# A change to a kernel

A Trainium2 kernel in raw Bass. Each change is traced through the code before it is run; then its result is given, and at the end why.

## The inputs

From the reference program:

~~~python
kernel_name = 'mk_prb_d1_jaxref_r4_01e920'
_drawn_inputs = setup_inputs
def setup_inputs(seed: int=0):
    np.random.seed(seed)
    _w = jnp.asarray
    def _L0_attn_setup():
        import jax, jax.numpy as jnp
        import numpy as np
        B, N, C = (2, 512, 256)
        H = 16
        D = C // H
        key = jax.random.key(seed)
        ks = jax.random.split(key, 5)
        s = 0.02
        return {'x': jax.random.normal(ks[0], (B, N, C), dtype=jnp.float32), 'qkv_w': jax.random.normal(ks[1], (C, 3 * C), dtype=jnp.float32) * s, 'qkv_b': jax.random.normal(ks[2], (3 * C,), dtype=jnp.float32) * s, 'proj_w': jax.random.normal(ks[3], (C, C), dtype=jnp.float32) * s, 'proj_b': jax.random.normal(ks[4], (C,), dtype=jnp.float32) * s}
    _L0_attn_in = _L0_attn_setup()
    def _L0_ffn_setup():
        import jax, jax.numpy as jnp
        import numpy as np
        DIM = 256
        HIDDEN = 768
        SCALE = 1.0 / 127.0
        def _dequant(w_int, dtype):
            return w_int.astype(dtype) * jnp.asarray(SCALE, dtype)
        key = jax.random.key(seed)
        k_x, k_g, k_u, k_d = jax.random.split(key, 4)
        x = jax.random.normal(k_x, (4, 512, DIM), dtype=jnp.float32)
        w_gate = jax.random.randint(k_g, (HIDDEN, DIM), -127, 128, dtype=jnp.int32)
        w_up = jax.random.randint(k_u, (HIDDEN, DIM), -127, 128, dtype=jnp.int32)
        w_down = jax.random.randint(k_d, (DIM, HIDDEN), -127, 128, dtype=jnp.int32)
        return {'x': x, 'w_gate': w_gate, 'w_up': w_up, 'w_down': w_down}
    _L0_ffn_in = _L0_ffn_setup()
    _d = {'L0_attn_x': _L0_attn_in['x'], 'L0_attn_qkv_w': _L0_attn_in['qkv_w'], 'L0_attn_qkv_b': _L0_attn_in['qkv_b'], 'L0_attn_proj_w': _L0_attn_in['proj_w'], 'L0_attn_proj_b': _L0_attn_in['proj_b'], 'L0_ffn_w_gate': _L0_ffn_in['w_gate'], 'L0_ffn_w_up': _L0_ffn_in['w_up'], 'L0_ffn_w_down': _L0_ffn_in['w_down']}
    _x0 = _d['L0_attn_x']
    _d['L0_attn_x'] = jax.random.normal(jax.random.fold_in(jax.random.key(seed), 1), (8, 512, 256), dtype=_x0.dtype)
    del _x0
    return _d
def setup_inputs(seed=0):
    import zlib
    import numpy as np
    out = dict(_drawn_inputs(seed))
    spreads = {}
    factors = {'L0_attn_qkv_w': 64.0,
     'L0_attn_qkv_b': 64.0,
     'L0_attn_proj_w': 64.0,
     'L0_attn_proj_b': 64.0}
    for name, (base, spread) in spreads.items():
        noise = np.random.default_rng([zlib.crc32(name.encode()), seed]).standard_normal(out[name].shape)
        drawn = base * np.exp(spread * noise) if base else spread * noise
        out[name] = jnp.asarray(drawn.astype(out[name].dtype))
    for name, factor in factors.items():
        out[name] = (out[name] * factor).astype(out[name].dtype)
    return out
~~~

## The kernel

This version passes the check below. Parts that the changes do not touch are left out, as marked.

~~~python
from contextlib import ExitStack
import concourse.bass as bass
from concourse import mybir
F32 = mybir.dt.float32
F32R = mybir.dt.float32r
I32 = mybir.dt.int32
ALU = mybir.AluOpType
ACT = mybir.ActivationFunctionType
AX_X = mybir.AxisListType.X
P = 128
ROWS = 8
TOK = 512
NT = TOK // P
C = 256
KC = C // P
HEADS = 16
HD = C // HEADS
HG = 4
NG = HEADS // HG
PAIRS = HEADS // 2
HID = 768
KH = HID // P
STEPS = NG * NT
LEAD = 6
SCALE = float(HD) ** -0.5
QUANT = 1.0 / 127.0
EPS = 1e-5
HALF = 64
STACK = 3 * HD
WITH_MAX = STACK + 2
CHUNK_BANKS = 3
WARM_UP = 8
SPREADS = 2
STACK_LOADS = 8
HIGH_AT = (0, 1)
BUSY_AFTER_LAST = 6
STEADY = [
    (0, 0, "up", 4, 0, (2,)), (0, 0, "gate", 4, 0, (0,)),
    (1, 0, "v", 1, 0, (1, 2)),
    (2, 0, "up", 5, 0, (1,)), (2, 0, "gate", 5, 0, (0,)), (2, 1, "max", 1, 0, (2,)),
    (3, 0, "xn", 0, 1, (1,)), (3, 0, "xn", 1, 1, (2,)),
    (4, 0, "proj", 0, -1, (0, 1)),
    (5, 0, "q", 0, 1, (2, 1)),
    (6, 0, "k", 0, 1, (0, 2)), (6, 1, "max", 2, 0, (1,)),
    (7, 0, "proj", 1, -1, (0, 1)),
    (8, 0, "q", 1, 1, (2,)), (8, 0, "k", 1, 1, (0,)),
    (9, 0, "down", 0, 0, (1, 2)),
    (10, 0, "down", 1, 0, (0, 1)), (10, 1, "max", 3, 0, (2,)),
    (11, 0, "up", 0, 1, (1,)), (11, 0, "gate", 0, 1, (0,)),
    (12, 0, "up", 1, 1, (2,)), (12, 0, "gate", 1, 1, (1,)),
    (13, 0, "up", 2, 1, (0,)), (13, 0, "gate", 2, 1, (2,)),
    (14, 0, "up", 3, 1, (1,)), (14, 0, "gate", 3, 1, (0,)), (14, 1, "max", 0, 1, (2,)),
    (15, 0, "v", 0, 1, (2, 1)),
]
ENDS = {"proj": (6, 0), "up": (0, 1)}
PART_TERMS = 6
TOGETHER = {("up", i): ("gate", i) for i in range(KH)} | {("q", 1): ("k", 1)}
IN_PARTS = (("v", 0), ("v", 1), ("q", 0), ("k", 0))
WPREP = ("wgate", "wup", "wdown")
FIRST_IN_ORDER = [
    (0, 0, "xn", 0, 1), (0, 0, "xn", 1, 1), (1, 0, "q", 0, 1), (1, 2, "k", 0, 1),
    (2, 0, "wgate", 0, 1), (2, 0, "wgate", 1, 1), (2, 0, "wgate", 2, 1),
    (3, 0, "wup", 0, 1), (3, 0, "wup", 1, 1), (3, 0, "wup", 2, 1),
    (4, 0, "wdown", 0, 1), (4, 0, "wdown", 1, 1), (4, 0, "wdown", 2, 1),
    (5, 0, "q", 1, 1), (6, 0, "k", 1, 1),
    (7, 0, "gate", 0, 1), (7, 2, "up", 0, 1),
    (10, 2, "gate", 1, 1), (11, 2, "up", 1, 1),
    (12, 2, "gate", 2, 1), (13, 2, "up", 2, 1), (13, 2, "max", 0, 1),
    (14, 2, "gate", 3, 1),
    (15, 0, "up", 3, 1), (15, 2, "v", 0, 1),
]
FIRST = [c + ((n % CHUNK_BANKS,),) for n, c in enumerate(FIRST_IN_ORDER)]
def any_chunk(like, kind, i):
    return True
def is_max(like, kind, i):
    return kind == "max"
def in_parts(like, kind, i):
    return like >= 0 and (kind, i) in IN_PARTS
def freed_by_act(like, kind, i):
    return kind in ("v", "up") or like >= 0 and kind in ("xn", "q", "k")
def freed_by_dve(like, kind, i):
    return in_parts(like, kind, i) or kind != "max" and not freed_by_act(like, kind, i)
def first_on_act(like, kind, i):
    return kind == "gate" or like == -1 and kind in ("xn", "q", "k") + WPREP
SPLITS = (("xn", 0), ("xn", 1), ("q", 0), ("k", 0), ("q", 1), ("k", 1))
WHOLE_AT = {item: n % 2 for n, item in enumerate(SPLITS)}
SQUARES_AFTER = ("gate", 1)
DECISION_AFTER = ("max", 0)
STATS_AT = ((5, 1), (6, 1), (7, 1), (10, 1))
AVERAGE_AT = (10, 2)
RESID_AT = ((8, 0), (9, 2))
ROW1_STATS_AT = ((4, 2), (5, 1), (5, 2), (6, 1))
ROW1_AVERAGE_AT = (7, 2)
HIGH_DELAY = 5
SLOTS = 3
LEAVE, INVERT, DIVIDE, RETURN, HIGH, LOW = 1, 2, 2, 4, 5, 5
class Row:
    def __init__(self, at, like):
        self.at, self.like = at, like
    def has(self, offset):
        return 0 <= self.like + offset < ROWS
def chunks_of(like):
    if like < 0:
        return FIRST
    return [c for c in STEADY if 0 <= like + c[4] < ROWS and not (like == ROWS and c[2] == "proj")]
def rows_of(engine, step):
    step(Row(-1, -1))
    step(Row(0, 0))
    with engine.Fori(1, ROWS - 2) as b:
        step(Row(b, 1))
    step(Row(ROWS - 2, ROWS - 2))
    step(Row(ROWS - 1, ROWS - 1))
    step(Row(ROWS, ROWS))
def count(row, which, chunk=None, kind=None, index=None):
    like = row.like
    mine = chunks_of(like)
    if chunk is None:
        (chunk,) = [c for c in mine if c[2:4] == (kind, index)]
    total = sum(which(r, *c[2:4]) for r in range(-1, like) for c in chunks_of(r))
    total += sum(which(like, *c[2:4]) for c in mine[:mine.index(chunk) + 1])
    return total + sum(which(0, *c[2:4]) for c in STEADY) * (row.at - like)
def chunk_named(like, kind, index):
    (chunk,) = [c for c in chunks_of(like) if c[2:4] == (kind, index)]
    return chunk
def count_all(like, which):
    return sum(which(r, *c[2:4]) for r in range(-1, like + 1) for c in chunks_of(r))
def products_of(like):
    return [c for c in chunks_of(like) if like >= 0 and c[2] not in ("max", "xn") and c[2:4] not in TOGETHER.values()]
def halved_of(like):
    return [c for c in products_of(like) if not in_parts(like, *c[2:4])]
def halved_up_to(row, chunk):
    before = sum(len(halved_of(r)) for r in range(row.like)) + halved_of(row.like).index(chunk) + 1
    return before + len(halved_of(1)) * (row.at - row.like)
# ... lines 134 to 144 left out
def build(nc, x, qkv_w, qkv_b, proj_w, proj_b, w_gate, w_up, w_down, out):
    x_rows = x.rearrange("b (t p) c -> b p t c", p=P)
    out_rows = out.rearrange("b (t p) c -> b p t c", p=P)
    q_spread = nc.dram_tensor("q_spread", [C, 2, TOK], F32, kind="Internal").ap()
    k_spread = nc.dram_tensor("k_spread", [C, 2, TOK], F32, kind="Internal").ap()
    with ExitStack() as ctx:
        def sb(name, shape, dt=F32):
            return ctx.enter_context(nc.sbuf_tensor(name, shape, dt))
        def ps(name, shape):
            return ctx.enter_context(nc.psum_tensor(name, shape, F32))
        def sem(name):
            return ctx.enter_context(nc.semaphore(name))
# ... lines 157 to 268 left out
        def left_at(row, step, slot, delay, groups=range(NG)):
            if row.like == ROWS:
                return None
            at = SLOTS * step + slot - delay
            for g in groups:
                for back in (0, 1):
                    r = Row(row.at - back, row.like - back)
                    if r.has(0) and SLOTS * (NT * (g + 1) - STEPS * back) == at:
                        return r, g
            return None
        def bank_of(chunk):
            banks = chunk[5]
            if len(banks) == 1:
                return dense[:, banks[0], :].rearrange("p (h n) -> p h n", h=2)
            return dense[:, banks[0]:banks[1] + 1:banks[1] - banks[0], 0:TOK // 2]
        def halves(x):
            return x.rearrange("p (h n) -> p h n", h=2)
        def wait_freed(engine, row, chunk, bank=None):
            if chunk[2] == "max":
                engine.wait_ge(max_low, count(row, is_max, chunk))
            elif freed_by_act(row.like, *chunk[2:4]) and (not in_parts(row.like, *chunk[2:4]) or bank == chunk[5][0]):
                engine.wait_ge(act_free, count(row, freed_by_act, chunk))
            else:
                engine.wait_ge(dve_free, count(row, freed_by_dve, chunk))
        def last_bank(t):
            return (dense[:, t, :] if t < CHUNK_BANKS else st_bank[:, 0, :])[:, 0:C]
        def chunks_at(row, step, slot):
            return [c for c in chunks_of(row.like) if c[:2] == (step, slot)]
        def splits_at(row, step):
            if row.like == -1:
                return []
            return [(c, len(SPLITS) * row.at + SPLITS.index(c[2:4])) for c in chunks_at(row, step, 0)
                    if c[2:4] in SPLITS]
        def gates_at(row, step, slot):
            if row.like == -1:
                return [c for c in chunks_at(row, step, slot) if c[2] == "gate"]
            return [c for c in chunks_at(row, step, 0) if c[2] == "gate" and slot == 2]
        def ups_first(row, step, slot):
            ups = [c[3] for c in chunks_at(row, step, slot) if c[2] == "up"]
            return [c for c in chunks_of(row.like) if c[2] == "gate" and c[3] in ups]
        def hidden_at(row, step, slot):
            found = []
            for back in (1, 0):
                r = Row(row.at - back, row.like - back)
                if -1 <= r.like <= ROWS:
                    before = SLOTS * (STEPS * back + step) + slot - HIGH_DELAY
                    found += [(r, c) for c in chunks_of(r.like) if c[2] == "up" and SLOTS * c[0] + c[1] == before]
            return found
        def number(row, kind, index):
            return count(row, lambda like, k, i: k == kind, kind=kind, index=index)
        def pair_ahead(row, step, half):
            s = step + LEAD
            if not 0 <= STEPS * row.like + s < STEPS * ROWS:
                return None
            n = 2 * (s % NT) + half
            return s % STEPS // NT, n // NT, n % NT, 2 * (STEPS * row.at + s) + half, s // STEPS
        def score_bank(row, half):
            return st_bank if row.like == -1 and half == 1 else s_bank
        def after_scores(row, step):
            return row.like == ROWS - 1 and step >= STEPS - LEAD
        def transposed_bank(row, step, half):
            return s_bank if after_scores(row, step) and half == 1 else st_bank
        def of_row(row, offset):
            return Row(row.at + offset, row.like + offset)
        def measured_at(row, step, slot):
            if row.like == -1 and (step, slot) in ROW1_STATS_AT:
                return ROW1_STATS_AT.index((step, slot)), 1
            if row.has(0) and row.has(2) and (step, slot) in STATS_AT:
                return STATS_AT.index((step, slot)), row.at + 2
            return None
        def averaged_at(row, step, slot):
            if row.like == -1 and (step, slot) == ROW1_AVERAGE_AT:
                return 1
            if row.has(0) and row.has(2) and (step, slot) == AVERAGE_AT:
                return row.at + 2
            return None
        def weight_place(kind, i):
            w = {"wgate": w_g, "wup": w_u, "wdown": w_d}[kind]
            if kind == "wdown":
                return w, (slice(None), slice(2 * i, 2 * i + 2), slice(None))
            return w, (slice(None), slice(None), slice(C * i, C * (i + 1)))
        @block.sync
        def _(sp):
            def load_x(at):
                sp.dma_start(xn[:, :, :], x_rows[at]).then_inc(x_in, 16)
            def raw_weight(n, dst, src):
                sp.dma_start(dst, src).then_inc(w_in[n], 16)
            def spread_heads(row, kind, i):
                to, which = (q_spread, 0) if kind == "q" else (k_spread, 1)
                if row.like == -1:
                    sp.wait_ge(dve_free, count(row, freed_by_dve, kind=kind, index=i))
                else:
                    sp.wait_ge(split_low, len(SPLITS) * row.at + SPLITS.index((kind, i)) + 1)
                sp.dma_start(to[P * i:P * (i + 1)], qk_parts[i][:, which, :, :].bitcast(F32)).then_inc(spread[i], 16)
            def heads_spread(row, i):
                sp.wait_ge(bias_in, 16)
                sp.wait_ge(spread[i], 16 * SPREADS * (row.at + 2))
# ... lines 366 to 379 left out
            def load_max(row, g):
                sp.wait_ge(bias_in, 16)
                sp.wait_ge(max_low, count(row, is_max, kind="max", index=g))
                for part in range(2):
                    at = STACK + part
                    sp.dma_start(q_stack[at:at + HALF + 1:HALF, 2 * g:2 * g + 2].bitcast(F32),
                                 max_t[part][:, :].bitcast(F32)).then_inc(max_in[g], 16)
            def store(row, half):
                tiles = slice(half * NT // 2, (half + 1) * NT // 2)
                sp.wait_ge(bias_in, 16)
                sp.wait_ge(dve_free, count(row, freed_by_dve, kind="proj", index=half))
                sp.dma_start(out_rows[row.at - 1, :, tiles], resid[:, tiles, :]).then_inc(out_done[half], 16)
            def load_resid(row, half):
                tiles = slice(half * NT // 2, (half + 1) * NT // 2)
                if row.has(-1):
                    sp.wait_ge(bias_in, 16)
                    sp.wait_ge(out_done[half], 16 * row.at)
                sp.dma_start(resid[:, tiles, :], x_rows[row.at, :, tiles]).then_inc(resid_in[half], 16)
            def step(row):
                if row.like == -1:
# ... lines 400 to 402 left out
                    sp.dma_start(qk_bias[:, :], qkv_b[0:2 * C].rearrange("(k p) -> p k", p=P),
                                 allow_slow_non_contiguous=True).then_inc(qk_bias_in, 16)
                    raw_weight(0, raw_qkv, qkv_w.rearrange("(k p) n -> p k n", p=P))
                    raw_weight(2, raw_g.bitcast(I32).rearrange("p (k n) -> p k n", n=C),
# ... lines 407 to 412 left out
                    sp.dma_start(v_bias[:, :], qkv_b[2 * C:3 * C].rearrange("(k p) -> p k", p=P),
                                 allow_slow_non_contiguous=True).then_inc(v_bias_in, 16)
                    sp.dma_start(p_bias[:, :], proj_b.partition_broadcast(P)).then_inc(bias_in, 16)
                if row.like == 0:
# ... lines 417 to 469 left out
        def _(pool):
# ... lines 471 to 478 left out
            def deviation(number):
                pool.wait_ge(moments_done, NT * (number + 1))
                nc.gpsimd.tensor_tensor(rstd[:, :], moments[:, :, 1], eps[:, :], ALU.add).then_inc(var_done, 1)
                pool.wait_ge(var_done, number + 1)
                nc.gpsimd.tensor_tensor(rstd[:, :], rstd[:, :], minus_half[:, :], ALU.pow).then_inc(rstd_done, 1)
            def normalise(number):
                pool.wait_ge(const_pool, 1)
                pool.wait_ge(rstd_done, number + 1)
                for t in range(NT):
                    nc.gpsimd.tensor_scalar(xn[:, t, :], xn[:, t, :], moments[:, t, 0:1], rstd[:, t:t + 1],
                                            ALU.subtract, ALU.mult).then_inc(xn_done, 1)
            def hidden_product(row, chunk):
                m = chunk[3]
                (up,) = [c for c in chunks_of(row.like) if c[2:4] == ("up", m)]
                wait_freed(pool, row, up)
                wait_freed(pool, row, chunk)
                nc.gpsimd.tensor_tensor(gated[:, m % 2, :], gated[:, m % 2, :], hid[:, m % 2, :],
                                        ALU.mult).then_inc(hid_product, 1)
            def hidden_low(row, chunk):
                m = chunk[3]
                pool.wait_ge(hid_high, number(row, "up", m))
                nc.gpsimd.tensor_tensor(hid_t[1][:, m, :], gated[:, m % 2, :], hid_t[0][:, m, :].bitcast(F32),
                                        ALU.subtract).then_inc(hid_low, 1)
# ... lines 502 to 511 left out
            def divide(row, g):
                pool.wait_ge(inv_done, NG * row.at + g + 1)
                if NG * row.like + g > 1:
                    pool.wait_ge(ot_done, 2 * row.at + g // 2)
                nc.gpsimd.tensor_tensor(o_norm[:, :, g % 2, :], o_blocks[:, :, 0:HD],
                                        inv_sum[:, :].unsqueeze(2).broadcast_to([P, TOK // 32, HD]),
                                        ALU.mult).then_inc((even_divided, odd_divided)[g % 2], 1)
            def attention_low(row, g):
                i = g // 2
                pool.wait_ge(ot_high, 2 * row.at + i + 1)
                nc.gpsimd.tensor_tensor(ot_parts[:, i, 1, :], ot[:, :], ot_parts[:, i, 0, :].bitcast(F32),
                                        ALU.subtract).then_inc((ot_low0, ot_low1)[i], 1)
            def step(row):
                if row.like == -1:
                    deviation(0)
                    pool.wait_ge(v_bias_in, 16)
                    nc.gpsimd.tensor_copy(v_bias_rows[:, :, :], v_bias[:, :].unsqueeze(2).broadcast_to([P, KC, P])
                                          ).then_inc(v_bias_wide, 1)
                    pool.wait_ge(dense_done, count(row, any_chunk, kind="wup", index=2))
                    nc.gpsimd.memset(v_ones[:, :, :, :], 1.0).then_inc(v_ones_ready, 1)
                for s in range(STEPS):
                    for slot in range(SLOTS):
                        if row.has(0) and (s, slot) in RESID_AT:
                            half = RESID_AT.index((s, slot))
                            pool.wait_ge(p_bias_ready, 1)
                            pool.wait_ge(resid_in[half], 16 * (row.at + 1))
                            for t in range(2 * half, 2 * half + 2):
                                nc.gpsimd.tensor_tensor(resid[:, t, :], resid[:, t, :], p_bias[:, :],
                                                        ALU.add).then_inc(resid_ready, 1)
                        if left_at(row, s, slot, DIVIDE):
                            divide(*left_at(row, s, slot, DIVIDE))
                        if left_at(row, s, slot, LOW, (1, 3)):
                            attention_low(*left_at(row, s, slot, LOW, (1, 3)))
                        if slot == 2:
                            for chunk, n in splits_at(row, s):
                                split_into_low(chunk, n)
                        for r, chunk in hidden_at(row, s, slot):
                            hidden_low(r, chunk)
                        for chunk in gates_at(row, s, slot) if row.has(0) else ups_first(row, s, slot):
                            hidden_product(row, chunk)
                        averaged = averaged_at(row, s, slot)
                        if averaged is not None:
                            deviation(averaged)
                            normalise(averaged)
            rows_of(pool, step)
        @block.scalar
        def _(act):
            def split_high_of_weights(n, dst, src):
                act.wait_ge(w_in[n], 16)
                nc.scalar.activation(dst, src, ACT.Copy).then_inc(w_high, 1)
# ... lines 562 to 570 left out
            def take(row, chunk):
                _, _, kind, i, offset, _ = chunk
                bank = halves(dense[:, chunk[5][0], :]) if in_parts(row.like, kind, i) else bank_of(chunk)
                act.wait_ge(dense_done, count(row, any_chunk, chunk))
                if kind in ("xn", "q", "k") and row.has(0):
                    n = len(SPLITS) * row.at + SPLITS.index((kind, i))
                    if len(SPLITS) * row.like + SPLITS.index((kind, i)) >= 2:
                        act.wait_ge(split_low, n - 1)
                    to = halves(whole[:, WHOLE_AT[kind, i], :])
                    if kind == "xn":
                        nc.scalar.activation(to, bank, ACT.Copy).then_inc(act_free, 1)
                    else:
                        which = 0 if kind == "q" else 1
                        nc.scalar.activation(to, bank, ACT.Identity, bias=qk_bias[:, KC * which + i:KC * which + i + 1]
                                             ).then_inc(act_free, 1)
                elif kind == "xn":
                    nc.scalar.activation(halves(xn_t[0][:, i, :]), bank, ACT.Copy).then_inc(act_done, 1)
                elif kind in ("q", "k"):
                    which = 0 if kind == "q" else 1
                    act.wait_ge(qk_bias_in, 16)
                    nc.scalar.activation(halves(qk_parts[i][:, which, HIGH_AT[which], :]), bank, ACT.Identity,
                                         bias=qk_bias[:, KC * which + i:KC * which + i + 1]).then_inc(act_done, 1)
                elif kind == "v":
                    if row.has(0):
                        if row.like > 0 or i == 0:
                            act.wait_ge(dve_free, count(Row(row.at - 1 + (i == 0), row.like - 1 + (i == 0)), freed_by_dve,
                                                        kind="v", index=1 - i))
                        nc.scalar.activation(halves(v_part[:, :]), bank, ACT.Copy).then_inc(act_free, 1)
                        return
                    act.wait_ge(v_ones_ready, 1)
                    nc.scalar.activation(v_ones[:, 2 * i:2 * i + 2, :, 0:HD],
                                         bank.rearrange("p t (h d) -> p t h d", d=HD),
                                         ACT.Copy).then_inc(act_free, 1)
                elif kind == "max":
                    places = dense[0:HG * NT, chunk[5][0], 0:P]
                    if count(Row(row.like, row.like), is_max, chunk) > 1:
                        act.wait_ge(max_in[(i - 1) % NG], 32 * (row.at + (1 if i else 0) + offset))
                    nc.scalar.activation(max_t[0][:, :], places, ACT.Copy).then_inc(max_high, 1)
                elif kind == "gate":
                    if number(Row(row.like, row.like), kind, i) > 2:
                        act.wait_ge(hid_low, number(row, kind, i) - 2)
                    nc.scalar.activation(halves(gated[:, i % 2, :]), bank, ACT.Tanh,
                                         scale=0.5 * QUANT).then_inc(act_done, 1)
                elif kind == "up":
                    if number(Row(row.like, row.like), kind, i) > 2:
                        act.wait_ge(hid_product, number(row, kind, i) - 2)
                    nc.scalar.activation(halves(hid[:, i % 2, :]), bank, ACT.Copy,
                                         scale=0.5 * QUANT ** 3).then_inc(act_free, 1)
                else:
                    w, cols = weight_place(kind, i)
                    nc.scalar.activation(w[0][cols], bank, ACT.Copy).then_inc(act_done, 1)
            def split_into_high(row, chunk, n):
                _, _, kind, i, _, _ = chunk
                wait_freed(act, row, chunk)
                if kind == "xn":
                    high = xn_t[0][:, i, :]
                else:
                    which = 0 if kind == "q" else 1
                    high = qk_parts[i][:, which, HIGH_AT[which], :]
                    act.wait_ge(spread[i], 16 * SPREADS * (row.at + 1))
                nc.scalar.activation(high, whole[:, WHOLE_AT[kind, i], :], ACT.Copy).then_inc(split_high, 1)
# ... lines 632 to 635 left out
                    if n:
                        act.wait_ge(squares_done, n)
                    low = w[1][:, :, :].rearrange("p k n -> p (k n)").bitcast(F32)
                    nc.scalar.activation(raw[:, 0:KH * C], low, ACT.Square,
                                         accum_out=low_squares[:, n:n + 1]).then_inc(squares_done, 1)
            def attention_high(row, g):
                i = g // 2
                act.wait_ge(ot_done, 2 * row.at + i + 1)
                if row.has(-1):
                    act.wait_ge(dense_done, count(row, any_chunk, kind="proj", index=1))
                nc.scalar.activation(ot_parts[:, i, 0, :], ot[:, :], ACT.Copy).then_inc(ot_high, 1)
            def hidden_high(row, chunk):
                m = chunk[3]
                act.wait_ge(hid_product, number(row, "up", m))
                nc.scalar.activation(hid_t[0][:, m, :], gated[:, m % 2, :], ACT.Copy).then_inc(hid_high, 1)
            def step(row):
                if row.like == -1:
                    split_high_of_weights(0, w_qkv[0][:, :, 0:C], raw_qkv[:, :, 0:C])
                for s in range(STEPS):
                    for slot in range(SLOTS):
                        if row.has(0) and slot in (0, 2):
                            exp(row, s, slot // 2)
                        if slot == 2:
                            for chunk, n in splits_at(row, s):
                                split_into_high(row, chunk, n)
                        if left_at(row, s, slot, HIGH, (1, 3)):
                            attention_high(*left_at(row, s, slot, HIGH, (1, 3)))
                        for chunk in chunks_at(row, s, slot):
                            if chunk[2] not in ("gate", "proj", "down"):
                                take(row, chunk)
                            if row.like == -1 and chunk[2] == "gate":
                                take(row, chunk)
                            if row.like == -1 and chunk[2:4] == ("xn", 1):
                                split_high_of_weights(0, w_qkv[0][:, :, C:3 * C], raw_qkv[:, :, C:3 * C])
                            if row.like == -1 and chunk[2:4] == ("wdown", 2):
                                split_high_of_weights(1, w_p[0][:, :, :], raw_p)
                            if row.like == -1 and chunk[2:4] == SQUARES_AFTER:
                                square_lows()
                        if row.has(0):
                            for chunk in gates_at(row, s, slot):
                                take(row, chunk)
                        for r, chunk in hidden_at(row, s, slot):
                            hidden_high(r, chunk)
            rows_of(act, step)
        @block.vector
        def _(dve):
            def statistics(t):
                nc.vector.bn_stats(stats[:, t, :], xn[:, t, :]).then_inc(stats_done, 1)
            def statistics_done(number):
                dve.wait_ge(stats_done, NT * (number + 1))
            def normalise_first():
                dve.wait_ge(rstd_done, 1)
                for t in range(NT):
                    nc.vector.tensor_scalar(xn[:, t, :], xn[:, t, :], moments[:, t, 0:1], rstd[:, t:t + 1],
                                            ALU.subtract, ALU.mult).then_inc(xn_done, 1)
            def average():
                for t in range(NT):
                    nc.vector.bn_aggr(moments[:, t, :], stats[:, t, :]).then_inc(moments_done, 1)
            def maxima(row, s, half):
                g, pair, qt, n, ahead = pair_ahead(row, s, half)
                dve.wait_ge(s_done, n + 1)
                nc.vector.tensor_reduce(neg_max[:, g % 2, :, NT * pair + qt], score_bank(row, half)[:, :, :], AX_X,
                                        ALU.max, negate=True).then_inc(max_done, 1)
            def take(row, chunk):
                _, _, kind, i, offset, _ = chunk
                bank = bank_of(chunk)
                if first_on_act(row.like, kind, i):
                    dve.wait_ge(act_done, count(row, first_on_act, chunk))
                else:
                    dve.wait_ge(dense_done, count(row, any_chunk, chunk))
                if kind == "xn":
                    nc.vector.tensor_tensor(halves(xn_t[1][:, i, :]), bank, halves(xn_t[0][:, i, :].bitcast(F32)),
                                            ALU.subtract).then_inc(dve_free, 1)
                elif kind in ("q", "k"):
                    which = 0 if kind == "q" else 1
                    high = HIGH_AT[which]
                    nc.vector.scalar_tensor_tensor(halves(qk_parts[i][:, which, 1 - high, :]), bank,
                                                   qk_bias[:, KC * which + i:KC * which + i + 1],
                                                   halves(qk_parts[i][:, which, high, :].bitcast(F32)),
                                                   ALU.add, ALU.subtract).then_inc(dve_free, 1)
                elif kind == "gate":
                    part = halves(gated[:, i % 2, :])
                    nc.vector.scalar_tensor_tensor(part, part, 1.0, bank, ALU.add, ALU.mult).then_inc(dve_free, 1)
                elif kind in ("down", "proj"):
                    if kind == "down":
                        dve.wait_ge(resid_ready, NT * row.at + 2 * i + 2)
                    else:
                        dve.wait_ge(dve_free, count(of_row(row, -1), freed_by_dve, kind="down", index=i))
                    both = resid[:, 2 * i:2 * i + 2, :]
                    nc.vector.tensor_tensor(both, bank, both, ALU.add).then_inc(dve_free, 1)
                else:
                    w, cols = weight_place(kind, i)
                    nc.vector.tensor_tensor(w[1][cols], bank, w[0][cols].bitcast(F32),
                                            ALU.subtract).then_inc(dve_free, 1)
            def split_maxima(row, chunk):
                dve.wait_ge(max_high, count(row, is_max, chunk))
                nc.vector.tensor_tensor(max_t[1][:, :], dense[0:HG * NT, chunk[5][0], 0:P], max_t[0][:, :].bitcast(F32),
                                        ALU.subtract).then_inc(max_low, 1)
            def add_part(row, chunk):
                _, _, kind, i, _, _ = chunk
                dve.wait_ge(act_free, count(row, freed_by_act, chunk))
                part = dense[:, chunk[5][1], :]
                if kind == "v":
                    dve.wait_ge(pv_done, STEPS * row.at + (STEPS - 2 if i == 0 else 0))
                    apart = "p (t h d) -> p t h d"
                    nc.vector.tensor_tensor(v_ones[:, 2 * i:2 * i + 2, :, 0:HD], part.rearrange(apart, t=2, d=HD),
                                            v_part[:, :].rearrange(apart, t=2, d=HD), ALU.add).then_inc(dve_free, 1)
                else:
                    place = whole[:, WHOLE_AT[kind, i], :]
                    nc.vector.tensor_tensor(place, part, place, ALU.add).then_inc(dve_free, 1)
            def leave(row, g):
                dve.wait_ge(pv_done, STEPS * row.at + NT * (g + 1))
                if NG * row.like + g > 0:
                    dve.wait_ge(odd_divided if g % 2 == 0 else even_divided, 2 * row.at + (g + 1) // 2)
                nc.vector.transpose(o_blocks[:, :, :].rearrange("p b d -> p (b d)"), o_bank[:, :]).then_inc(o_left, 1)
            def invert(row, g):
                dve.wait_ge(o_left, NG * row.at + g + 1)
                nc.vector.reciprocal(inv_sum[:, :], o_blocks[:, :, HD]).then_inc(inv_done, 1)
# ... lines 754 to 762 left out
            def last_group():
                dve.wait_ge(pv_done, STEPS * ROWS)
                dve.wait_ge(even_divided, 2 * ROWS)
                for h in range(2):
# ... lines 767 to 779 left out
                    nc.vector.transpose(ot[:, queries], o_norm[:, blocks, :, :].rearrange("p b a d -> p (b a d)")
                                        ).then_inc(last_ot, 1)
                dve.wait_ge(dve_free, count(Row(ROWS - 1, ROWS - 1), freed_by_dve, kind="down", index=1))
                for t in range(NT):
                    dve.wait_ge(last_projected, t + 1)
# ... lines 785 to 795 left out
            def split_low(n, dst, src, high):
                dve.wait_ge(w_high, n)
                nc.vector.tensor_tensor(dst, src, high.bitcast(F32), ALU.subtract).then_inc(w_low, 1)
            def to_float(n, ints):
                dve.wait_ge(w_in[n], 16)
                nc.vector.tensor_copy(ints, ints.bitcast(I32)).then_inc(w_float, 1)
# ... lines 802 to 817 left out
            def decide():
                dve.wait_ge(squares_sum, 1)
                nc.vector.tensor_scalar(all_exact[:, :], o_bank[0:1, 0:1], 0.0, None,
                                        ALU.is_equal).then_inc(exact_known, 1)
            def step(row):
                if row.like == -1:
                    for t in range(NT):
                        if t % 2 == 0:
                            dve.wait_ge(x0_in[t // 2], 16)
                        statistics(t)
                    statistics_done(0)
                    average()
                    normalise_first()
                    split_low(1, w_qkv[1][:, :, 0:C], raw_qkv[:, :, 0:C], w_qkv[0][:, :, 0:C])
                for s in range(STEPS):
                    for slot in range(SLOTS):
                        measured = measured_at(row, s, slot)
                        averaged = averaged_at(row, s, slot)
                        if averaged is not None:
                            statistics_done(averaged)
                        for chunk in chunks_at(row, s, slot):
                            if chunk[2] == "proj":
                                take(row, chunk)
                        if slot in (0, 2) and pair_ahead(row, s, slot // 2):
                            maxima(row, s, slot // 2)
                        for chunk in chunks_at(row, s, slot):
                            if chunk[2] == "down":
                                take(row, chunk)
                            if in_parts(row.like, *chunk[2:4]):
                                add_part(row, chunk)
                            if chunk[2] == "max":
                                split_maxima(row, chunk)
                        if measured and measured[0] == 0:
                            dve.wait_ge(x_in, 16 * measured[1])
                        if measured:
                            statistics(measured[0])
                        if averaged is not None:
                            average()
                        attention_out(row, s, slot)
                        if row.like == -1:
                            for chunk in chunks_at(row, s, slot):
                                if freed_by_dve(-1, *chunk[2:4]):
                                    take(row, chunk)
                                prepare(chunk[2:4])
                        else:
                            for chunk in gates_at(row, s, slot):
                                take(row, chunk)
            rows_of(dve, step)
        @block.tensor
        def _(pe):
            SPLIT = ((0, 0), (1, 0), (0, 1))
            STATIONARY_EXACT = ((0, 0), (0, 1))
            MOVING_EXACT = ((0, 0), (1, 0))
            def scores_t(row, s, half):
                g, kt = s // NT, s % NT
                n = 2 * (STEPS * row.at + s) + half
                pair = 2 * g + half
                if kt == 0 and half == 0:
                    pe.wait_ge(max_in[g], 32 * (row.at + 1))
                if after_scores(row, s - 1):
                    pe.wait_ge(exp_done, n - 1)
                elif after_scores(row, s) and half == 1:
                    pe.wait_ge(max_done, 2 * STEPS * ROWS)
                elif STEPS * row.like + s > 0 or half > 0:
                    pe.wait_ge(exp_done, n)
                else:
                    pe.wait_ge(max_done, 2 * LEAD)
                for r in range(2):
                    rows = slice(HALF * r, HALF * r + WITH_MAX)
                    done = nc.tensor.matmul(transposed_bank(row, s, half)[:, r, :],
                                            k_stack[rows, pair, P * kt:P * (kt + 1)], q_stack[rows, pair, :],
                                            start=True, stop=True, tile_position=(HALF * r, 0))
                done.then_inc(st_done, 1)
            def scores(row, s, half):
                g, p, qt, n, ahead = pair_ahead(row, s, half)
                pair = 2 * g + p
                if p == 0 and qt == 0:
                    pe.wait_ge(stack_in[g], 16 * STACK_LOADS * (row.at + ahead + 1))
                if row.like >= 0:
                    pe.wait_ge(max_done, n)
                elif STEPS * row.like + s + LEAD > 0:
                    pe.wait_ge(max_done, n - 1)
                for r in range(2):
                    rows = slice(HALF * r, HALF * r + STACK)
                    done = nc.tensor.matmul(score_bank(row, half)[:, r, :], q_stack[rows, pair, P * qt:P * (qt + 1)],
                                            k_stack[rows, pair, :], start=True, stop=True, tile_position=(HALF * r, 0))
                done.then_inc(s_done, 1)
            def probs_v(row, s):
# ... lines 906 to 918 left out
                done.then_inc(pv_done, 1)
            def product(bank, stationary, moving, tiles, parts=SPLIT, moving_low=None):
                for n, (a, b) in enumerate(parts):
                    if b == 1 and moving_low is not None:
# ... lines 923 to 927 left out
            def terms_in(spec):
                return len(spec[3])
            def half_product(spec, swap, some=slice(None)):
                banks, stationary, moving, terms = spec
                for n, (a, b, k) in list(enumerate(terms))[some]:
# ... lines 933 to 965 left out
            def tokens(h):
                return slice(TOK // 2 * h, TOK // 2 * (h + 1))
            def tile(t):
                return slice(P * t, P * (t + 1))
            def terms_of(parts, tiles):
                return [(a, b, k) for a, b in parts for k in range(tiles)]
            def wait_banks(row, chunks):
                for chunk in chunks:
                    for r, user, bank in users_before(row, chunk):
                        if user not in chunks or r.like != row.like:
                            wait_freed(pe, r, user, bank)
            def chunk_before(row, chunk, exact):
                _, _, kind, i, offset, _ = chunk
                bank = dense[:, chunk[5][0], :]
# ... lines 980 to 1016 left out
            def transposed_rows(bank, i):
                for t in range(NT):
                    done = nc.tensor.transpose(bank[:, tile(t)], xn[:, t, tile(i)], ident[:, :])
                return done
            def chunk_products(row, chunk, exact):
                _, _, kind, i, offset, _ = chunk
                wait_banks(row, [chunk])
                if kind == "max":
                    pe.wait_ge(max_done, 2 * NT * (NG * (row.at + offset) + i + 1))
                    done = nc.tensor.transpose(dense[0:HG * NT, chunk[5][0], 0:P],
                                               neg_max[:, i % 2, :, :].rearrange("p r n -> p (r n)"), ident[:, :])
                elif row.like == -1:
                    done = chunk_before(row, chunk, exact)
                else:
                    if i == 0:
                        pe.wait_ge(xn_done, NT * (row.at + 2))
                    done = transposed_rows(dense[:, chunk[5][0], :], i)
                done.then_inc(dense_done, 1)
            def made_together(row, chunk):
                return [chunk] + [c for c in chunks_of(row.like) if c[2:4] == TOGETHER.get(chunk[2:4])]
            def spec_of(row, chunk, exact):
                _, _, kind, i, offset, _ = chunk
                made = made_together(row, chunk)
# ... lines 1040 to 1052 left out
                return (banks, lambda h, a, k: ot_parts[:, k, a, tile(2 * i + h)], lambda h, b, k: w_p[b][:, k, :],
                        terms_of(SPLIT, KC))
            def begin_product(row, chunk, exact):
                wait_banks(row, made_together(row, chunk))
                if in_parts(row.like, *chunk[2:4]):
                    product_in_parts(row, chunk, 0)
                    return
                if chunk[2:4] == ("down", 0):
                    pe.wait_ge(hid_high, KH * (row.at + 1))
                    pe.wait_ge(hid_low, KH * (row.at + 1))
                elif chunk[2:4] == ("proj", 0):
                    pe.wait_ge(ot_low0, row.at)
                    pe.wait_ge(ot_low1, row.at)
                half_product(spec_of(row, chunk, exact), 0).then_inc(half_made, 1)
            def end_product(row, chunk, exact, part):
                if in_parts(row.like, *chunk[2:4]):
                    if part == 2:
                        product_in_parts(row, chunk, 1).then_inc(dense_done, 1)
                    return
                spec = spec_of(row, chunk, exact)
                of_all = terms_in(spec)
                ahead, behind = (0, of_all) if long_product(chunk) else ENDS[chunk[2]]
                some = (slice(0, ahead), slice(ahead, of_all - behind), slice(of_all - behind, of_all))[part]
                if some.start == some.stop:
                    return
                if some.start == 0:
                    pe.wait_ge(half_made, halved_up_to(row, chunk))
                done = half_product(spec, 1, some)
                if some.stop == of_all:
                    done.then_inc(dense_done, len(made_together(row, chunk)))
            def project_first_half():
# ... lines 1084 to 1086 left out
                for t in range(NT):
                    if t == CHUNK_BANKS:
                        pe.wait_ge(exp_done, 2 * STEPS * ROWS - 1)
                    for n, (a, b) in enumerate(SPLIT):
                        nc.tensor.matmul(last_bank(t), ot_parts[:, 0, a, P * t:P * (t + 1)], w_p[b][:, 0, :],
                                         start=n == 0, stop=False)
            def project_last_half():
                pe.wait_ge(w_last_in, 16)
                for t in range(NT):
                    pe.wait_ge(last_ot, t // 2 + 1)
                    nc.tensor.matmul(last_bank(t), ot[:, P * t:P * (t + 1)], w_last[:, :],
                                     start=False, stop=True).then_inc(last_projected, 1)
            def project_v_bias():
                pe.wait_ge(v_bias_wide, 1)
                pe.wait_ge(w_in[1], 16)
                for k in range(KC):
                    done = nc.tensor.matmul(o_bank[:, 0:C], v_bias_rows[:, k, :], raw_p[:, k, :],
                                            start=k == 0, stop=k == KC - 1)
                done.then_inc(v_bias_projected, 1)
            def sum_squares():
                pe.wait_ge(p_bias_ready, 1)
                pe.wait_ge(squares_done, 3)
                for n in range(3):
                    done = nc.tensor.matmul(o_bank[0:1, 0:1], minus_half[:, 0:1], low_squares[:, n:n + 1],
                                            start=n == 0, stop=n == 2)
                done.then_inc(squares_sum, 1)
            def stay_busy(turns):
                for _ in range(turns):
                    nc.tensor.transpose(st_bank[:, 1, 0:P], ident[:, :], ident[:, :])
            def chunks(row, s, slot, exact):
                for chunk in chunks_at(row, s, slot):
                    if row.like == -1 or chunk[2] in ("max", "xn"):
                        chunk_products(row, chunk, exact)
                    if row.like == -1 and chunk[2:4] == ("xn", 1):
                        stay_busy(8)
                    if row.like == -1 and chunk[2:4] == ("wdown", 2):
                        project_v_bias()
                    if row.like == -1 and chunk[2:4] == DECISION_AFTER:
                        sum_squares()
            def long_product(chunk):
                return chunk[2] == "down" or chunk[2:4] == ("q", 1)
            def product_at(row, s):
                found = [c for c in products_of(row.like) if c[0] == s]
                return found[0] if found else None
            def step(row, exact):
                for s in range(STEPS):
                    chunks(row, s, 0, exact)
                    here = product_at(row, s)
                    if here and s == 0:
                        begin_product(row, here, exact)
                    if here:
                        end_product(row, here, exact, 0)
                    if row.has(0):
                        scores_t(row, s, 0)
                    if here:
                        end_product(row, here, exact, 1)
                    if pair_ahead(row, s, 0):
                        scores(row, s, 0)
                    if here:
                        end_product(row, here, exact, 2)
                    if after_scores(row, s):
                        scores_t(row, s, 1)
                    if row.like == ROWS and s == 0:
                        project_first_half()
                    if 0 < STEPS * row.like + s <= STEPS * ROWS:
                        probs_v(row, s)
                        if row.like == ROWS:
                            stay_busy(BUSY_AFTER_LAST)
                            project_last_half()
                    chunks(row, s, 1, exact)
                    if row.has(0) and not after_scores(row, s):
                        scores_t(row, s, 1)
                    ahead = product_at(row, s + 1)
                    if pair_ahead(row, s, 1):
                        scores(row, s, 1)
                    if ahead:
                        begin_product(row, ahead, exact)
                    chunks(row, s, 2, exact)
            def rows_from_0(exact):
                step(Row(0, 0), exact)
                with pe.Fori(1, ROWS - 2) as b:
                    step(Row(b, 1), exact)
                step(Row(ROWS - 2, ROWS - 2), exact)
                step(Row(ROWS - 1, ROWS - 1), exact)
                step(Row(ROWS, ROWS), exact)
            pe.wait_ge(ident_ready, 1)
            with pe.Fori(0, WARM_UP):
                for t in range(NT):
                    nc.tensor.transpose(o_bank[:, P * t:P * (t + 1)], ident[:, :], ident[:, :])
            step(Row(-1, -1), False)
            pe.wait_ge(exact_known, 1)
            flag = pe.value_load(all_exact[0:1, 0:1], min_val=0, max_val=1)
            with pe.If(flag == 1):
                rows_from_0(True)
            with pe.Else():
                rows_from_0(False)
_INS = ["L0_attn_x", "L0_attn_qkv_w", "L0_attn_qkv_b", "L0_attn_proj_w", "L0_attn_proj_b",
        "L0_ffn_w_gate", "L0_ffn_w_up", "L0_ffn_w_down"]
def kernel(**inputs):
# ... lines 1186 to 1188 left out
    from concourse.bass_utils import run_bass_kernel_spmd as _run
    nc = _bacc.Bacc("TRN2", target_bir_lowering=False, num_devices=1)
    arrays, args = {}, []
    for name in _INS:
        a = _np.ascontiguousarray(inputs[name])
        arrays[f"in_{name}"] = a
        args.append(nc.dram_tensor(f"in_{name}", a.shape, _mybir.dt.from_np(a.dtype), kind="ExternalInput").ap())
    out = nc.dram_tensor("out_0", (ROWS, TOK, C), F32, kind="ExternalOutput").ap()
# ... lines 1197 to 1200 left out
~~~

## The check

Each version is built for the chip and then run in the instruction-level simulator with its race detector on. The run must end, and the outputs must be finite and agree with the reference within bounds. A version can fail by a data race, a semaphore race, a deadlock, NaN or inf, wrong values, a read of memory that it has not written, or a refusal by the build. The simulator fills memory that was never written with NaN and refuses most reads of bytes that still belong to an earlier tile.

## Change 1, to the kernel above

~~~diff
--- before.py
+++ after.py
@@ -37,19 +37,19 @@
 STEADY = [
     (0, 0, "up", 4, 0, (2,)), (0, 0, "gate", 4, 0, (0,)),
     (1, 0, "v", 1, 0, (1, 2)),
-    (2, 0, "up", 5, 0, (1,)), (2, 0, "gate", 5, 0, (0,)), (2, 1, "max", 1, 0, (2,)),
+    (2, 0, "up", 5, 0, (1,)), (2, 0, "gate", 5, 0, (0,)), (2, 0, "max", 1, 0, (2,)),
     (3, 0, "xn", 0, 1, (1,)), (3, 0, "xn", 1, 1, (2,)),
     (4, 0, "proj", 0, -1, (0, 1)),
     (5, 0, "q", 0, 1, (2, 1)),
-    (6, 0, "k", 0, 1, (0, 2)), (6, 1, "max", 2, 0, (1,)),
+    (6, 0, "k", 0, 1, (0, 2)), (6, 0, "max", 2, 0, (1,)),
     (7, 0, "proj", 1, -1, (0, 1)),
     (8, 0, "q", 1, 1, (2,)), (8, 0, "k", 1, 1, (0,)),
     (9, 0, "down", 0, 0, (1, 2)),
-    (10, 0, "down", 1, 0, (0, 1)), (10, 1, "max", 3, 0, (2,)),
+    (10, 0, "down", 1, 0, (0, 1)), (10, 0, "max", 3, 0, (2,)),
     (11, 0, "up", 0, 1, (1,)), (11, 0, "gate", 0, 1, (0,)),
     (12, 0, "up", 1, 1, (2,)), (12, 0, "gate", 1, 1, (1,)),
     (13, 0, "up", 2, 1, (0,)), (13, 0, "gate", 2, 1, (2,)),
-    (14, 0, "up", 3, 1, (1,)), (14, 0, "gate", 3, 1, (0,)), (14, 1, "max", 0, 1, (2,)),
+    (14, 0, "up", 3, 1, (1,)), (14, 0, "gate", 3, 1, (0,)), (14, 0, "max", 0, 1, (2,)),
     (15, 0, "v", 0, 1, (2, 1)),
 ]
 ENDS = {"proj": (6, 0), "up": (0, 1)}
@@ -660,7 +660,7 @@
                                 split_into_high(row, chunk, n)
                         if left_at(row, s, slot, HIGH, (1, 3)):
                             attention_high(*left_at(row, s, slot, HIGH, (1, 3)))
-                        for chunk in chunks_at(row, s, slot):
+                        for chunk in sorted(chunks_at(row, s, slot), key=lambda c: row.has(0) and c[2] != "max"):
                             if chunk[2] not in ("gate", "proj", "down"):
                                 take(row, chunk)
                             if row.like == -1 and chunk[2] == "gate":
@@ -843,10 +843,13 @@
                         for chunk in chunks_at(row, s, slot):
                             if chunk[2] == "down":
                                 take(row, chunk)
-                            if in_parts(row.like, *chunk[2:4]):
+                            if in_parts(row.like, *chunk[2:4]) and chunk[2] != "v":
                                 add_part(row, chunk)
                             if chunk[2] == "max":
                                 split_maxima(row, chunk)
+                        for chunk in chunks_at(row, s, 0) if slot == 2 else ():
+                            if in_parts(row.like, *chunk[2:4]) and chunk[2] == "v":
+                                add_part(row, chunk)
                         if measured and measured[0] == 0:
                             dve.wait_ge(x_in, 16 * measured[1])
                         if measured:
@@ -1113,8 +1116,10 @@
             def stay_busy(turns):
                 for _ in range(turns):
                     nc.tensor.transpose(st_bank[:, 1, 0:P], ident[:, :], ident[:, :])
-            def chunks(row, s, slot, exact):
+            def chunks(row, s, slot, exact, maxima=None):
                 for chunk in chunks_at(row, s, slot):
+                    if maxima is not None and row.has(0) and maxima != (chunk[2] == "max"):
+                        continue
                     if row.like == -1 or chunk[2] in ("max", "xn"):
                         chunk_products(row, chunk, exact)
                     if row.like == -1 and chunk[2:4] == ("xn", 1):
@@ -1130,7 +1135,7 @@
                 return found[0] if found else None
             def step(row, exact):
                 for s in range(STEPS):
-                    chunks(row, s, 0, exact)
+                    chunks(row, s, 0, exact, False)
                     here = product_at(row, s)
                     if here and s == 0:
                         begin_product(row, here, exact)
@@ -1144,6 +1149,8 @@
                         scores(row, s, 0)
                     if here:
                         end_product(row, here, exact, 2)
+                    if row.has(0):
+                        chunks(row, s, 0, exact, True)
                     if after_scores(row, s):
                         scores_t(row, s, 1)
                     if row.like == ROWS and s == 0:
~~~

### Trace

1. The diff, hunk by hunk.
 - `STEADY`: four `max` entries go from slot 1 to slot 0 of steps 2, 6, 10, 14. Banks stay (2),(1),(2),(2) and the list order stays.
 - ACT: slot chunks are sorted so that `max` comes first when `row.has(0)`. Touches `max_high`, `act_free`, `max_t[0]`.
 - DVE: `add_part` for `v` leaves the slot 0 loop and runs in slot 2 of the same step. Touches `v_ones`, `v_part`, `dve_free`.
 - PE `chunks`: a new `maxima` filter.
 - PE `step`: the slot 0 call passes False.
 - PE `step`: a new call with True after `end_product(..., 2)`, ahead of `probs_v`.

2. Is every chunk issued exactly once? For rows 0 to 7 the False call skips `max` and the True call skips everything else. `xn` at step 3 still runs in the first call. Row -1 uses `FIRST`, where `max` is (13,2); `row.has(0)` is False there, so `continue` never fires, and `if row.has(0):` keeps the second call off. For row 8, offset 0 and 1 fail `0 <= like + c[4] < ROWS` and `proj` is excluded, so the list is empty. The slot 1 call finds nothing in steady rows. Coverage is complete.

3. Do the `dense_done` increments keep the order that `count` assumes? `count` follows the list order: step 2 up, gate, max; step 6 k, max; step 10 down, max; step 14 up, gate, max. On PE, `ENDS["up"] = (0, 1)` leaves a last term for part 2, which increments by 2. `k` 0 is in parts and increments in `if part == 2`. `down` is long, so `(ahead, behind) = (0, of_all)` puts it all in part 2. The True call follows part 2 each time. TensorE matmuls complete in program order, as the Trainium skill's TensorE page states, so the order matches.

4. Do the `dve_free` increments keep theirs? Step 0 gate 4 is taken at slot 2, step 1 `v` at slot 2, step 2 gate 5 at slot 2. Step 14 gate 3 is at slot 2, step 15 `v` at slot 2. Steps 1 and 15 hold no gate, `down` or `proj`, so nothing listed after `v` passes it. `act_free` does not count `max`, so the sort only moves `max_high` relative to it; `max` itself is ordered by `max_low`, in group order. Counts hold.

5. Does PE's max at step 2 block on something that needs PE later? It waits `max_done` for 8*(4*at+2) = 32at+16. Step 1 half 1 has s = 7, n = 32at+15, so `maxima` at (1,2) gives 32at+16. That needs `s_done` from `scores(1,1)`, issued in PE step 1. Bank 2 was last used by `v` 1 with banks (1,2); bank 2 is not `chunk[5][0]`, so `wait_freed` asks for `dve_free` of that `v`. DVE now does that add at (1,2), after the same maxima. It waits `act_free` from ACT (1,0) and `pv_done` 16*at, met by PE's step 0. The body of `users_before` is left out; this takes the previous user in list order. No cycle forms.

6. Then DVE (2,0): `maxima(2,0)` waits `scores(2,0)`, which PE issues before the True call; afterwards `split_maxima` waits `max_high`. ACT (2,0) has exp first, on `scores_t(2,0)`, also before the max. ACT's max take waits `max_in[0] >= 32*(at+1)`, which `scores_t(0,0)` already required of PE. Likewise max 2 needs `max_in[1]`, required at `scores_t(4,0)`; max 3 needs `max_in[2]`, required at step 8; the step 14 one needs `max_in[3]`, required at step 12. Each load is therefore already met.

7. Step 6 has opposite orders: ACT takes max then `k` 0, while DVE does `add_part` of `k` 0, then `split_maxima`. Can they lock? DVE waits `act_free` of `k`; ACT reaches it after max, which needs only PE and `max_in[1]`. PE's max 2 uses bank 1, last used by `q` 0 as its second bank, hence `dve_free` from DVE (5,0). It wants `max_done` 32at+24, given by (5,2): s = 11, n = 32at+23. ACT's `k` take needs `split_low` n-1 = 6at+2, from the `xn` splits of step 3. ACT passes, then DVE does.

8. Step 10: bank 2 was `down` 0's second half, freed by DVE at (9,0), whose product ended in PE step 9. In row 7 `pair_ahead` is None from step 10; the max waits 8*(28+4) = 256, all maxima through (9,2). The later `scores_t(row, s, 1)` now follows the max and its waits are already among those. Step 14: bank 2 belongs to gate 2, taken by DVE at (13,2) behind `attention_out`. That body is left out; its printed delays put group 2's leave at (12,1) on `pv_done` 16at+12, incremented in PE step 12, and the other stages follow from it. The new position ahead of `probs_v(14)` does not depend on that instruction.

9. Does the later `v` add starve a reader or a bank? `v` 1 fills tiles 2 and 3, first multiplied at `probs_v` s = 3; `v` 0 of the next row, added at (15,2), is first needed there at s = 1. The body of `probs_v` is left out, so its exact wait is not visible. Bank side: `begin_product` of `up` 5 and `gate` 5 at the end of step 1 uses bank 1, `v`'s first bank, freed by `act_free`, and bank 0, gate 4, an earlier `dve_free`. `v` 0 has banks (2,1); next row's `v` 1 wants bank 1 by `dve_free` at the end of its step 0, after DVE (15,2), which depends on `scores(15,1)` only. Row 7 has no offset 1 chunk, so nothing dangles.

10. Can `v_ones` or `v_part` be overwritten early? `add_part` keeps `pv_done` 16at+14 for `v` 0 (tile 1 of the last group, step 13, is counted at PE step 14) and 16at for `v` 1. ACT's `v` take still waits `dve_free` of the previous `v`: at step 1 that is (15,2) of the row before. A later add only makes that wait longer.

11. Are the max buffers safe earlier? `max_t[0]` is rewritten after `max_in` of the previous group, covering both DMAs; `max_t[1]` after `max_high`. `neg_max` slot 1 is next written at (6,0), behind `scores(6,0)`, after the step 2 transpose on PE. `q_stack` max rows of group 1 were last read by the previous row's `scores_t`, ahead of this transpose on the same queue. The following users of the banks, `xn` 1, `proj` 1, `v` 0, wait `max_low`, which now comes sooner.

12. The SP's main `step` is left out, so where `load_max` is called cannot be read; the printed `load_max` waits on counts that are unchanged. No verdict can rest on an unseen slot there.

13. Weighing: no certain fault was met. The riskiest change is PE's max in bank 2 at step 2 ahead of `probs_v`, with `v` 1 freed later; `wait_freed` with `dve_free` closes the race, and (1,2) needing only `scores(1,1)` closes the cycle. The remaining risk is a wait or load placement in an unseen part. The forecast is a pass.

Verdict before the run: it passes the check (chance of passing: 87 in 100).

### Result

The version passed the check. It also gave the right result on a Trainium2 chip.

## Why change 1 passed

A near version deadlocked:

~~~text
DeadlockException: Deadlock detected!
simulate(): machine quiescent with 35 timeline(s) still parked — deadlock:
  core 0 I-114: parked on SemWait { wait: SyncWait { sync_type: semaphore, id: 166, ant_name: Some("max_low"), wait_mode: sem_ge_imm, wait_value: Some(1), wait_reg: None }, receive_overhead_ns: 0 }
  core 0 I-1939: parked on SemWait { wait: SyncWait { sync_type: semaphore, id: 141, ant_name: Some("s_done"), wait_mode: sem_ge_imm, wait_value: Some(13), wait_reg: None }, receive_overhead_ns: 7 }
[cut]
~~~

From that version to this one:

~~~diff
--- before.py
+++ after.py
@@ -661,5 +661,5 @@
                         if left_at(row, s, slot, HIGH, (1, 3)):
                             attention_high(*left_at(row, s, slot, HIGH, (1, 3)))
-                        for chunk in sorted(chunks_at(row, s, slot), key=lambda c: c[2] != "max"):
+                        for chunk in sorted(chunks_at(row, s, slot), key=lambda c: row.has(0) and c[2] != "max"):
                             if chunk[2] not in ("gate", "proj", "down"):
                                 take(row, chunk)
@@ -846,9 +846,9 @@
                             if in_parts(row.like, *chunk[2:4]) and chunk[2] != "v":
                                 add_part(row, chunk)
+                            if chunk[2] == "max":
+                                split_maxima(row, chunk)
                         for chunk in chunks_at(row, s, 0) if slot == 2 else ():
                             if in_parts(row.like, *chunk[2:4]) and chunk[2] == "v":
                                 add_part(row, chunk)
-                            if chunk[2] == "max":
-                                split_maxima(row, chunk)
                         if measured and measured[0] == 0:
                             dve.wait_ge(x_in, 16 * measured[1])
~~~

The version holds because every `max` chunk still gets exactly one `split_maxima`, in row -1 as well. `FIRST` puts its one `max` at `(13, 2, "max", 0, 1)`, while the steady ones moved to slot 0. In the passing version `split_maxima` stays in `for chunk in chunks_at(row, s, slot)`, which finds both; only the `v` add went into the loop over `chunks_at(row, s, 0) if slot == 2`.

The near version had `if chunk[2] == "max":` inside that second loop. At row -1, step 13, slot 2 it looks up slot 0, which holds no `max`, so the first `max_low` increment is never issued there. This follows from the printed code.

The message fits. I-114 is parked on `max_low` at 1, the count of exactly this chunk. By order in `FIRST`, that `max` has bank 0 (21 % 3), as does `v` 0 (24 % 3), so PE at (15,2) would likely stop on it; SP's `load_max` waits for the same value. The message names neither engine. With PE there, `s_done` stands at 12, and I-1939 waiting for 13 is likely `maxima` of row 0, step 0, half 0: n = 12, waiting for n + 1.

The trace in hindsight. The forecast was right. Steps 3 to 8 closed the steady-row counts and cycles. The place where the near version broke was not tested: step 2 checks row -1 for PE only, and no step follows DVE's `split_maxima` there.
False: step 9, "depends on `scores(15,1)` only"; that `add_part` also waits `act_free` and `pv_done` 16at+14. False likewise: step 13, "(1,2) needing only `scores(1,1)`"; the `v` 1 add there also waits `act_free` and `pv_done` 16at, as step 5 had said. False by omission: step 11 lists "`xn` 1, `proj` 1, `v` 0" as next users; after max 3 in bank 2 it is `up` 1 at step 12, and row 0 has no `proj`.
Steps 5, 6, 8, 9 and 12 leaned on left-out `users_before`, `exp`, `attention_out`, `probs_v` and `step`; the pass settles those doubts for the tested runs.

To carry over. When a per-chunk action moves to a loop that looks up a fixed slot, check every schedule table that feeds it, including the prologue's `FIRST`, so that each chunk's increment is still issued once on every engine.
